# A change to a kernel

A Trainium2 kernel in raw Bass. Each change is traced through the code before it is run; then its result is given, and at the end why.

## The inputs

The reference program's inputs, by name, type and shape:

~~~text
x: float32 [8, 128, 512]
ctx_4096: float32 [8, 128, 512]
mask_BxSxS2_ff1: float32 [8, 128, 128]
L0_attn_Wq: float32 [512, 512]
L0_attn_bq: float32 [512]
L0_attn_Wk: float32 [512, 512]
L0_attn_bk: float32 [512]
L0_attn_Wv: float32 [512, 512]
L0_attn_bv: float32 [512]
L0_attn_Wo: float32 [512, 512]
L0_attn_bo: float32 [512]
L0_xattn_wq: float32 [512, 4096]
L0_xattn_wk: float32 [512, 1024]
L0_xattn_wv: float32 [512, 1024]
L0_xattn_wo: float32 [4096, 512]
L0_ffn_gate_qweight: int32 [64, 1376]
L0_ffn_gate_scales: float16 [4, 1376]
L0_ffn_gate_zeros: int32 [4, 172]
L0_ffn_up_qweight: int32 [64, 1376]
L0_ffn_up_scales: float16 [4, 1376]
L0_ffn_up_zeros: int32 [4, 172]
L0_ffn_down_qweight: int32 [172, 512]
L0_ffn_down_scales: float16 [11, 512]
L0_ffn_down_zeros: int32 [11, 64]
~~~

## The kernel

This version passes the check below. Parts that the changes do not touch are left out, as marked.

~~~python
from contextlib import ExitStack
import numpy as np
import concourse.bass as bass
from concourse import mybir
ALU = mybir.AluOpType
ACT = mybir.ActivationFunctionType
AX_X = mybir.AxisListType.X
F32 = mybir.dt.float32
F16 = mybir.dt.float16
BF16 = mybir.dt.bfloat16
I32 = mybir.dt.int32
U16 = mybir.dt.uint16
P = 128
NB, S, D = 8, 128, 512
# ... lines 15 to 18 left out
BH = HALF // S
# ... lines 20 to 23 left out
INTER, GS, PACK = 1376, 128, 8
NI = -(-INTER // P)
IPAD = NI * P
NR = 3 * NI
# ... lines 28 to 44 left out
T0 = STEPS1 + 6
IDLE = 16
STEPS = len(ORDER) * BH
END = T0 + STEPS
def fill_plan():
# ... lines 50 to 55 left out
    plan += [(T0, "o", (4,)), (T0, "o", (5,)), (T0 + 1, "o", (6,)), (T0 + 1, "o", (7,))]
    plan += [(T0 + 2, "k", (2,)), (T0 + 2, "t", (0, 4)), (T0 + 2, "t", (0, 5)), (T0 + 3, "t", (0, 6)), (T0 + 3, "t", (0, 7))]
    plan += [(T0 + 4, "q", (2, 0)), (T0 + 4, "q", (2, 1)), (T0 + 5, "q", (2, 2)), (T0 + 6, "q", (2, 3)), (T0 + 6, "v", (2,))]
    for block in range(3, len(ORDER)):
        s = T0 + BH * (block - 1) - 1
        plan += [(s, "q", (block, 0)), (s, "k", (block,)), (s + 1, "q", (block, 1)), (s + 2, "q", (block, 2)),
                 (s + 3, "q", (block, 3)), (s + 3 if block < len(ORDER) - 1 else s + 4, "v", (block,))]
    plan += [(END - 5, "t", (1, 0)), (END - 5, "t", (1, 1)), (END - 4, "t", (1, 2)), (END - 3, "t", (1, 3))]
# ... lines 64 to 73 left out
def find_fill(kind, *what):
    return FILLS.index(next(f for f in FILLS if f[1] == kind and f[2] == what))
# ... lines 76 to 83 left out
def weight_plan():
    qkv = {0: [39, 41, 42, 43, 44, 45], 1: [54, 55, 56, 57, 58, 59]}
    out = {0: [50, 52, 60, 61], 1: [T0 + 2, T0 + 3, T0 + 4, T0 + 5]}
    for g in range(2, G):
        s, room = FILLS[last_fill(g - 2)][0] + 1, FILLS[first_fill(g)][0] - FILLS[last_fill(g - 2)][0] - 1
        qkv[g] = [s + p for p in range(6)] if room >= 6 else [s, s, s + 1, s + 1, s + 2, s + 2]
        s = T0 + last_merge(g - 2) + 4
# ... lines 91 to 94 left out
X_SLOT = {0: 10, 1: 12, 2: 14, 3: 15}
CTX_SLOT = {(1, 0): 9, (1, 1): 11, (1, 2): 25, (1, 3): 29}
POOL_CTX_SLOT = {(0, 0): 25, (0, 1): 27, (0, 2): 29, (0, 3): 31}
WO1_SLOT = {0: 35, 1: 39, 2: 41, 3: 43}
TABLE_SLOT, MASK_SLOT, BIAS_SLOT, SCALES_SLOT = 18, 23, 17, 26
POOL_QKV, POOL_OUT = (0, 1), (0,)
APPLY_SLOT = {(0, b): FILLS[find_fill("o", b)][0] + 1 for b in range(NB)}
APPLY_SLOT.update({(1, b): T0 + BH * (BLOCK_OF[(G - 1, b // BH)]) + b % BH + 5 for b in range(NB)})
LATE_TURN = {APPLY_SLOT[(1, b)] + 1: b for b in range(BH, NB)}
NSPLIT = 4
CODED = [(i, h) for i in range(NSPLIT, NI) for h in range(NHALF)]
GATE_UP = [(i, 0) for i in range(NSPLIT)] + CODED
WOVEN = [(i, 1) for i in range(NSPLIT)]
PER_WOVEN = 3
CODE_BANK = 0, 1, 6, 7, 0, 1, 2, 3
WOVEN_BANK = 4, 5
GU_POS = {ih: n for n, ih in enumerate(GATE_UP)}
FIRST_LATE = min(n for n, (_, h) in enumerate(GATE_UP) if h == 1)
def is_coded(n):
    return GATE_UP[n][0] >= NSPLIT
def coded_before(n):
    return max(0, n - NSPLIT)
def woven_at(c, step):
# ... lines 118 to 125 stand in the diff
DOWN_CODES = (7, 8, 9, 10)
DOWN_SPLIT = tuple(i for i in range(NI) if i not in DOWN_CODES)
LAST_TILE = {b: max(v for v in range(STEPS) if ORDER[v // BH][1] * BH + v % BH == b) for b in range(NB)}
def decoder_kernel(nc, x, xT, ctxT, mask, wqT, wkT, wvT, woT, bq, bk, bv, bo, xwq, xwk, xwv, xwo,
                   fq, fs, fz, fc, stack_d, tables_d, ident_d, tri_d, cosq_d, sinq_d, cosk_d, sink_d, shq_d, shz_d, out):
    with ExitStack() as ctx:
        def sem(name):
            return ctx.enter_context(nc.semaphore(name))
        def sb(name, shape, dt, stack=ctx):
            return stack.enter_context(nc.sbuf_tensor(name, shape, dt))
        bank = [ctx.enter_context(nc.psum_tensor(f"bank{i}", [P, 512], F32)) for i in range(8)]
        res = sb("res", [P, NB, D], F32)
        aTh = sb("aTh", [P, NK, T], F16)
        aTl = sb("aTl", [P, NK, T], F16)
        prob = sb("prob", [P, 2, 512], F32)
        pT = sb("pT", [P, 2, 2, 512], F16)
        nmax = sb("nmax", [P, 2, 4], F32)
        ebias = sb("ebias", [P, 2, 4], F32)
        ident = sb("ident", [P, P], F32)
        identb = sb("identb", [P, P], BF16)
        tri = sb("tri", [P, P], BF16)
        mbias = sb("mbias", [P, NB, S], BF16)
        bcol = sb("bcol", [P, 3, NK], F32)
# ... lines 149 to 163 left out
        scol16 = sb("scol16", [P, (NI - NSPLIT) * 2 * NK], F16)
        scol = sb("scol", [P, NI - NSPLIT, 2, NK], F32)
# ... lines 166 to 207 left out
        tst = at(30, "tst", [P, 2, 2, 3 * D], F16)
        nib = at(42, "nib", [P, 3 * D], U16)
# ... lines 210 to 217 left out
        wdc = {i: at(wd_at[i], f"wdc{i}", [P, D], F16) for i in DOWN_CODES}
        wds = {i: at(wd_at[i] + 1, f"wds{i}", [P, D], F16) for i in DOWN_CODES}
        part = at(42, "part", [P, 2, len(DOWN_CODES), D], F32)
# ... lines 221 to 228 left out
        early_in, table_in, res_in, wo1_in, codes_tab_in = (
            sem("early_in"), sem("table_in"), sem("res_in"), sem("wo1_in"), sem("codes_tab_in"))
        w1_in, ctx_in, x_in = sem("w1_in"), [sem("ctx_in0"), sem("ctx_in1")], [sem(f"x_in{k}") for k in range(NK)]
        x_late, w1_first, bias_in = sem("x_late"), [sem(f"w1_first{i}") for i in range(6)], sem("bias_in")
        first_hi, first_lo, idle_zero, idle_done = sem("first_hi"), sem("first_lo"), sem("idle_zero"), sem("idle_done")
        xT_hi, xT_lo, cT_hi, cT_lo = sem("xT_hi"), sem("xT_lo"), sem("cT_hi"), sem("cT_lo")
        consts_ready, mask_ready, res_ready, zeroed, power_set = (
            sem("consts_ready"), sem("mask_ready"), sem("res_ready"), sem("zeroed"), sem("power_set"))
        scaled_bias, wo1_hi, wo1_ready = sem("scaled_bias"), sem("wo1_hi"), sem("wo1_ready")
        w1_hi, w1_lo = sem("w1_hi"), sem("w1_lo")
        piece_scaled, piece_hi = sem("piece_scaled"), sem("piece_hi")
        k1_psum, q1_psum, v1_psum = sem("k1_psum"), sem("q1_psum"), sem("v1_psum")
        k1_f32, q1_f32, v1_hi, v1_lo = sem("k1_f32"), sem("q1_f32"), sem("v1_hi"), sem("v1_lo")
        qk_hi, qk_lo = sem("qk_hi"), sem("qk_lo")
        k1_out, q1_out, stack_in = sem("k1_out"), sem("q1_out"), [sem("stack_in0"), sem("stack_in1")]
        s_psum, nmax_done, ebias_done, exp_done = sem("s_psum"), sem("nmax_done"), sem("ebias_done"), sem("exp_done")
        t_psum, pT_hi, pT_lo = sem("t_psum"), sem("pT_hi"), sem("pT_lo")
        pv_done, rden_done, onrm_done, oT_psum = sem("pv_done"), sem("rden_done"), sem("onrm_done"), sem("oT_psum")
        oT_hi, oT_lo = sem("oT_hi"), sem("oT_lo")
        ln_sum, ln_stat, ln_aggr, ln_ve, ln_rs, ln_out = (
            sem("ln_sum"), sem("ln_stat"), sem("ln_aggr"), sem("ln_ve"), sem("ln_rs"), sem("ln_out"))
        xt_hi, late_psum, late_hi, late_lo = sem("xt_hi"), sem("late_psum"), sem("late_hi"), sem("late_lo")
        xq_in, xkv_in, xo_in = sem("xq_in"), sem("xkv_in"), sem("xo_in")
        xq_hi, xq_lo, xo_hi, xo_lo = sem("xq_hi"), sem("xq_lo"), sem("xo_hi"), sem("xo_lo")
        fill_psum, fill_free, rope_rot, rope_hi, rope_lo = (
            sem("fill_psum"), sem("fill_free"), sem("rope_rot"), sem("rope_hi"), sem("rope_lo"))
        v2_hi = sem("v2_hi")
        c_seeded = sem("c_seeded")
        c_s, c_nmax, c_ebias, c_exp = sem("c_s"), sem("c_nmax"), sem("c_ebias"), sem("c_exp")
        c_dens, c_rden, c_pnrm, c_pn_hi, c_pn_lo = sem("c_dens"), sem("c_rden"), sem("c_pnrm"), sem("c_pn_hi"), sem("c_pn_lo")
        c_pT_in = [sem("c_pT_in0"), sem("c_pT_in1")]
        c_pv, c_o_hi, c_o_lo, c_wo, c_acc = sem("c_pv"), sem("c_o_hi"), sem("c_o_lo"), sem("c_wo"), sem("c_acc")
        tab_step, tab_ready, tab_out, codes_in = sem("tab_step"), sem("tab_ready"), sem("tab_out"), [sem("codes_in0"), sem("codes_in1")]
        f_nib, f_dif, f_deq, f_whi, f_wlo, f_dlo = (
# ... lines 263 to 270 stand in the diff
            sem("f_code"), sem("scol_ready"), sem("f_cb"), sem("f_left"), sem("f_sum"), [sem("f_total0"), sem("f_total1")])
        f_y, f_y16, out_done = sem("f_y"), sem("f_y16"), sem("out_done")
        def split_products(pe, out_ap, ah, al, bh, bl, first, last):
            pe.matmul(out_ap, ah, bh, start=first, stop=False)
            pe.matmul(out_ap, ah, bl, start=False, stop=False)
            return pe.matmul(out_ap, al, bh, start=False, stop=last)
        def rope_out(f):
            _, kind, what = FILLS[f]
            if kind == "k":
                return k2h[:, what[0] % 2, :], k2l[:, what[0] % 2, :]
            return q2h[:, what[0] % 2, what[1], :], q2l[:, what[0] % 2, what[1], :]
        def block_cols(n):
            half = ORDER[n][1]
            return slice(half * HALF, (half + 1) * HALF)
        def batch_of(v):
            return ORDER[v // BH][1] * BH + v % BH
        def proj_bank(j, which):
            return bank[(3 * j + "kqv".index(which)) % 2]
        def turn_bank(u):
            return bank[4 + 3 * (u % 2)]
        def part_bank(use):
            return bank[(0, 1, 6, 7, 2, 3)[use % 6]]
        def last_bank(m):
# ... lines 294 to 298 left out
        def _(sp):
# ... lines 300 to 340 left out
                if g >= 1:
                    sp.wait_ge(xq_lo, 6 * g)
                for dst, w in ((xks, xwk), (xvs, xwv)):
                    sp.dma_start(dst[:, :, :], w.rearrange("(k p) n -> p k n", p=P)[:, :, g * DK:(g + 1) * DK]).then_inc(xkv_in, 16)
            def load_o(g):
                if g == 0:
                    sp.wait_ge(wo1_ready, NK)
                    sp.wait_ge(mask_ready, 1)
                    sp.wait_ge(res_ready, NB)
                else:
                    sp.wait_ge(xo_lo, 4 * g)
                sp.dma_start(xos[:, :, :], xwo.rearrange("(h p) n -> p h n", p=P)[:, g * QH:(g + 1) * QH, :]).then_inc(xo_in, 16)
            def turn_probabilities(v):
                sp.wait_ge(c_pn_lo, v + 1)
                if v >= 2:
                    sp.wait_ge(c_pv, v - 1)
                else:
                    sp.wait_ge(pv_done, STEPS1)
                sp.dma_start_transpose(pT[:, v % 2, :, :].rearrange("p c (h q) -> p (c h) q", q=S),
                                       pn[:, v % 2, :, :].rearrange("p c k -> p (c k)")).then_inc(c_pT_in[v % 2], 16)
            def load_codes(i):
                if i == 0:
                    sp.wait_ge(fill_free, find_fill("o", NB - 1) + 1)
# ... lines 364 to 369 stand in the diff
                sp.dma_start(tst[:, i % 2, :, :],
                             tables_d[:, 3 * i:3 * i + 3, :].rearrange("t m n -> t (m n)").partition_broadcast(P)).then_inc(codes_in[i % 2], 16)
                if i in DOWN_CODES:
                    sp.wait_ge(c_wo, STEPS)
                    sp.dma_start(wds[i][:, :], tables_d[1, 3 * i + 2, :].partition_broadcast(P)).then_inc(scales_in, 16)
            def load_first_w1(c, i, w):
                sp.dma_start(w1s[c][:, i, :, :],
                             w.rearrange("(k p) n -> p k n", p=P)[:, :, c * P:(c + 1) * P]).then_inc(w1_first[3 * c + i], 16)
            def load_ctx(half):
                sp.dma_start(xs[half][:, :, :],
                             ctxT.rearrange("(k p) t -> p k t", p=P)[:, :, half * HALF:(half + 1) * HALF]).then_inc(ctx_in[half], 16)
            load_first_w1(0, 0, wkT)
            for k in range(NK):
                sp.dma_start(xs[0][:, k, :], xT[k * P:(k + 1) * P, 0:HALF]).then_inc(x_in[k], 16)
            load_first_w1(0, 1, wqT)
            load_first_w1(0, 2, wvT)
            for i, w in enumerate((wkT, wqT, wvT)):
                load_first_w1(1, i, w)
            for dst, src in ((ident, ident_d), (tri_f, tri_d)):
                sp.dma_start(dst[:, :], src).then_inc(early_in, 16)
            keep_first_keys()
            bring_keys(0)
            sp.wait_ge(stack_in[0], 144)
# ... lines 393 to 426 left out
            for t in range(STEPS1 - 8, END + 1):
                if 1 <= t - T0:
                    turn_probabilities(t - T0 - 1)
# ... lines 430 to 439 left out
            for i in range(len(LOAD_CODES), NI):
# ... lines 441 to 448 left out
        def _(pool):
# ... lines 450 to 455 left out
            def split_keys(j):
# ... lines 457 to 460 left out
                nc.gpsimd.tensor_tensor(k1l[:, :], qkf[:, 0, :], k1h[:, :], ALU.subtract).then_inc(qk_lo, 1)
            def split_queries(j):
# ... lines 463 to 466 left out
                nc.gpsimd.tensor_tensor(q1l[:, :], qkf[:, 1, :], q1h[:, :], ALU.subtract).then_inc(qk_lo, 1)
# ... lines 468 to 472 left out
            def split_piece(hi, lo, src, lo_done, e=E_W):
# ... lines 474 to 479 left out
                nc.gpsimd.tensor_tensor(lo, src, hi, ALU.subtract).then_inc(lo_done, 1)
# ... lines 481 to 521 left out
            def rotated_lo(f):
# ... lines 523 to 525 left out
                nc.gpsimd.tensor_tensor(lo, rot[:, r % 2, :], hi, ALU.subtract).then_inc(rope_lo, 1)
# ... lines 527 to 532 left out
            def p_lo(v):
                pool.wait_ge(c_pn_hi, v + 1)
                nc.gpsimd.tensor_tensor(pn[:, v % 2, 1, :], prob[:, v % 2, :], pn[:, v % 2, 0, :], ALU.subtract).then_inc(c_pn_lo, 1)
            def scale_codes(i):
                pool.wait_ge(f_dif, i + 1)
                if 2 <= i < NSPLIT + 2:
                    pool.wait_ge(f_wlo, i - 1)
                if 2 <= i < NSPLIT + 2:
                    pool.wait_ge(f_dlo, i - 1)
                elif i >= 2:
                    pool.wait_ge(f_whi, NSPLIT + i - 1)
                    pool.wait_ge(f_dlo_late, i - 1 - NSPLIT)
                w = slice(0 if i < NSPLIT else 2 * D, 3 * D)
                nc.gpsimd.tensor_tensor(deq[:, i % 2, w], dif[:, i % 2, w], tst[:, i % 2, 1, w], ALU.mult).then_inc(f_deq, 1)
            def add_left(n, m):
                pool.wait_ge(f_left, 4 * coded_before(n) + 2 * m + 2)
                nc.gpsimd.tensor_tensor(left[m][:, 0, :], left[m][:, 0, :], left[m][:, 1, :], ALU.add).then_inc(f_sum, 1)
            def inter_lo(n):
                i, half = GATE_UP[n]
                cols = slice(half * HALF, (half + 1) * HALF)
                pool.wait_ge(f_ihi, n + 1)
                nc.gpsimd.tensor_tensor(inl[i][:, cols], gated[:, n % 2, :], inh[i][:, cols],
                                        ALU.subtract).then_inc(f_ilo, 1)
            def woven_lo(j):
                i, half = WOVEN[j]
                cols = slice(half * HALF, (half + 1) * HALF)
                pool.wait_ge(w_ihi, j + 1)
                nc.gpsimd.tensor_tensor(inl[i][:, cols], gated_w[:, :], inh[i][:, cols], ALU.subtract).then_inc(w_ilo, 1)
# ... lines 561 to 566 stand in the diff
                    pool.wait_ge(f_part, len(DOWN_CODES) * b + 2 * p + 2)
                    nc.gpsimd.tensor_tensor(part[:, b % 2, 2 * p, :], part[:, b % 2, 2 * p, :], part[:, b % 2, 2 * p + 1, :],
                                            ALU.add).then_inc(f_pair, 1)
                pool.wait_ge(f_pair, pairs * (b + 1))
                nc.gpsimd.tensor_tensor(part[:, b % 2, 0, :], part[:, b % 2, 0, :], part[:, b % 2, 2, :], ALU.add).then_inc(f_parts, 1)
            def inverse_sd(e):
                pool.wait_ge(ln_aggr, e + 1)
                if e >= 3:
                    pool.wait_ge(ln_out, e - 2)
                nc.gpsimd.tensor_scalar(lnve[:, e % 3, :], lnmv[:, e % 3, 1:2], EPS, None, ALU.add).then_inc(ln_ve, 1)
                pool.wait_ge(ln_ve, e + 1)
                nc.gpsimd.tensor_tensor(lnrs[:, e % 3, :], lnve[:, e % 3, :], power[:, :], ALU.pow).then_inc(ln_rs, 1)
            def inverse_sds(layer, t):
                for (norm, b), slot in APPLY_SLOT.items():
                    if norm == layer and slot == t + 1:
                        inverse_sd(layer * NB + b)
            for t in range(FIRST, END + 7):
                j, n, v = t // TILES1, t % TILES1, t - T0
                if 0 < j + 2 < BLOCKS and n == 6:
                    split_keys(j + 2)
                if 0 < j + 1 < BLOCKS and n == 0:
                    split_queries(j + 1)
                inverse_sds(0, t - 1)
# ... lines 590 to 592 left out
                if 1 <= v <= STEPS and t - 1 not in CODES_SLOT.values():
# ... lines 594 to 602 left out
                        rotated_lo(f)
                for f in fills_at(t):
                    if f in ROPES:
                        rotation_sum(f)
                for i in CODES_SLOT:
                    if CODES_SLOT[i] == t:
                        if v < STEPS:
                            p_lo(v)
                        scale_codes(i)
                if t == SCALES_SLOT:
                    pool.wait_ge(table_in, 112)
                    nc.gpsimd.tensor_copy(scol[:, :, :, :].rearrange("p i m k -> p (i m k)"), scol16[:, :]).then_inc(scol_ready, 1)
                for n in GU_USE:
                    if GU_USE[n] == t and n + 1 < len(GU_USE):
                        inter_lo(n)
            for n in range(len(GU_USE), len(GATE_UP)):
                i, half = GATE_UP[n]
                add_left(n, 0)
                add_left(n, 1)
                if half == 1 and i in DOWN_SPLIT:
                    down_lo(i)
                inter_lo(n - 1)
                for j in woven_at(n - NSPLIT, 3):
# ... lines 626 to 631 stand in the diff
                if b + 1 < NB:
                    add_parts(b + 1)
                inverse_sd(2 * NB + b)
        @block.scalar
        def _(act):
            def split_hi(dst, src, e):
                return nc.scalar.activation(dst, src, ACT.Copy, scale=2.0 ** e)
            def w1_split_hi(c, i):
                if c < 2:
                    act.wait_ge(w1_first[3 * c + i], 16)
                elif i == 0:
                    act.wait_ge(w1_in, 48)
                split_hi(w1h[c][:, i, :, :], w1s[c % 2][:, i, :, :], E_W).then_inc(w1_hi, 1)
            def k1_out_f32(j):
                act.wait_ge(k1_psum, j + 1)
                if j == 1:
                    act.wait_ge(first_lo, 1)
                elif j >= 2:
                    act.wait_ge(qk_lo, 2 * j - 3)
                act.wait_ge(scaled_bias, 3)
                column = dict(scale=2.0 ** (E_QK - E_X - E_W), bias=bcols[:, 1, j % NK:j % NK + 1])
                if j == 0:
                    nc.scalar.activation(k1h[:, :], proj_bank(j, "k")[:, :], ACT.Identity, **column).then_inc(first_hi, 1)
# ... lines 655 to 692 left out
            def seed_mask(v):
# ... lines 694 to 698 left out
                nc.scalar.copy(bank[2 + v % 2][:, :].rearrange("p (h k) -> p h k", h=QH),
# ... lines 700 to 715 left out
            def rotated_hi(f):
# ... lines 717 to 721 left out
                nc.scalar.copy(hi, rot[:, r % 2, :]).then_inc(rope_hi, 1)
# ... lines 723 to 778 left out
            for t in range(FIRST, T0):
# ... lines 780 to 818 left out
                                                bias=ebias[:, v % 2, j:j + 1], scale=2.0 ** (-E_QK - E_Q2),
                                                accum_out=den2[:, v % 2, j:j + 1])
                last.then_inc(c_exp, 1)
                act.wait_ge(c_exp, v + 1)
                split_hi(dens[:, v % 2, :], den2[:, v % 2, :], -E_P).then_inc(c_dens, 1)
            def p_hi(v):
                act.wait_ge(c_pnrm, v + 1)
                if v >= 2:
                    act.wait_ge(c_pT_in[v % 2], 16 * (v // 2))
                nc.scalar.copy(pn[:, v % 2, 0, :], prob[:, v % 2, :]).then_inc(c_pn_hi, 1)
            def o_hi(v):
                act.wait_ge(c_pv, v + 1)
                if v >= 2:
                    act.wait_ge(c_wo, v - 1)
                split_hi(o2h[:, v % 2, :, :], bank[4 + v % 2][:, :].rearrange("p (h t) -> p h t", h=QH), -E_P).then_inc(c_o_hi, 1)
            def weights_hi(i):
                act.wait_ge(f_deq, i + 1)
                if i == 2:
                    act.wait_ge(xo_lo, QH * G)
                if i == 3:
                    act.wait_ge(rope_lo, len(ROPES))
                if i < NSPLIT:
                    nc.scalar.activation(wgh[i][:, :, :].rearrange("p m n -> p (m n)"), deq[:, i % 2, 0:2 * D],
# ... lines 842 to 847 stand in the diff
                if c == 0 and m + k == 0:
                    act.wait_ge(scol_ready, 1)
                if c >= 1 and k == 0:
                    act.wait_ge(f_total[m], 2 * c - 1)
                nc.scalar.activation(left[m][:, k, :], bank[CODE_BANK[4 * m + k]][:, :], ACT.Copy,
                                     scale=scol[:, i - NSPLIT, m, k:k + 1]).then_inc(f_left, 1)
            def gate_silu(n):
                if n >= 2:
                    act.wait_ge(f_ilo, n - 1)
                if is_coded(n):
                    act.wait_ge(f_total[0], 2 * coded_before(n) + 2)
                    src, e = total[0], -E_X
                else:
                    act.wait_ge(f_gate, n + 1)
                    src, e = bank[2 * (n % 2)], -E_X - E_W
                nc.scalar.activation(gated[:, n % 2, :], src[:, :], ACT.Silu, scale=2.0 ** e).then_inc(f_gated, 1)
            def woven_silu(j):
                act.wait_ge(w_gate, j + 1)
                if j >= 1:
                    act.wait_ge(w_ilo, j)
                nc.scalar.activation(gated_w[:, :], bank[WOVEN_BANK[0]][:, :], ACT.Silu,
                                     scale=2.0 ** (-E_X - E_W)).then_inc(w_gated, 1)
            def woven_hi(j):
# ... lines 871 to 873 left out
            def inter_hi(n):
                i, half = GATE_UP[n]
# ... lines 876 to 878 left out
            for t in range(T0, END + 7):
                v = t - T0
# ... lines 881 to 884 left out
                if v < STEPS:
                    exps(v)
                if v + 2 < STEPS:
                    seed_mask(v + 2)
                rotations(fills_at(t - 1)[1:])
                weight_pieces(t)
                bank_splits([f for f in fills_at(t)[:1] if FILLS[f][1] == "v"])
                if 2 <= v <= STEPS + 1:
                    o_hi(v - 2)
                bank_splits([f for f in fills_at(t)[:1] if FILLS[f][1] == "t" and f not in turned_first(t)])
                bank_splits(fills_at(t)[1:])
                if t in LATE_TURN:
                    late_turned_hi(LATE_TURN[t])
                for i in WEIGHTS_SLOT:
                    if WEIGHTS_SLOT[i] == t:
                        weights_hi(i)
                for n in GU_USE:
                    if GU_USE[n] == t:
                        gate_silu(n)
                        if n + 1 < len(GU_USE):
                            inter_hi(n)
            for n in range(len(GU_USE), len(GATE_UP)):
# ... lines 907 to 922 stand in the diff
        @block.vector
        def _(dve):
            def split_lo(dst, src, hi, e):
                return nc.vector.scalar_tensor_tensor(out=dst, in0=src, scalar=2.0 ** e, in1=hi,
                                                      op0=ALU.mult, op1=ALU.subtract)
            def w1_split_lo(c, i):
                dve.wait_ge(w1_hi, 3 * c + i + 1)
                split_lo(w1l[c][:, i, :, :], w1s[c % 2][:, i, :, :], w1h[c][:, i, :, :], E_W).then_inc(w1_lo, 1)
            def ctx_split(half, k):
                cols, pieces = slice(half * HALF, (half + 1) * HALF), list(CTX_SLOT).index((half, k)) + 1
                dve.wait_ge(ctx_in[half], 16)
                nc.vector.tensor_scalar(cTh[:, k, cols], xs[half][:, k, :], 2.0 ** E_X, None, ALU.mult).then_inc(cT_hi, 1)
                dve.wait_ge(cT_hi, pieces)
                split_lo(cTl[:, k, cols], xs[half][:, k, :], cTh[:, k, cols], E_X).then_inc(cT_lo, 1)
            def wo1_split(k):
                dve.wait_ge(wo1_in, 16)
                nc.vector.tensor_scalar(woTh[:, k, :], woTs[:, k, :], 2.0 ** E_W, None, ALU.mult).then_inc(wo1_hi, 1)
                dve.wait_ge(wo1_hi, k + 1)
                split_lo(woTl[:, k, :], woTs[:, k, :], woTh[:, k, :], E_W).then_inc(wo1_ready, 1)
            def v1_split_lo(j):
                dve.wait_ge(v1_hi, j + 1)
                split_lo(v1l[:, j % 2, :, :, :].rearrange("p b h d -> p (b h) d"),
# ... lines 945 to 968 left out
            def turned_out(j):
# ... lines 970 to 974 left out
                nc.vector.scalar_tensor_tensor(out=oTl[:, c, cols], in0=bank[6][:, :], scalar=bias, in1=oTh[:, c, cols],
                                               op0=ALU.add, op1=ALU.subtract).then_inc(oT_lo, 1)
# ... lines 977 to 987 left out
            def normalised(layer, b):
                e, r = layer * NB + b, res[:, b, :]
                dve.wait_ge(ln_rs, e + 1)
                nc.vector.tensor_scalar(r, r, lnmv[:, e % 3, 0:1], lnrs[:, e % 3, :], ALU.subtract,
# ... lines 992 to 1073 left out
                    dve.wait_ge(c_wo, v - 1)
                split_lo(o2l[:, v % 2, :, :], bank[4 + v % 2][:, :].rearrange("p (h t) -> p h t", h=QH), o2h[:, v % 2, :, :],
                         -E_P).then_inc(c_o_lo, 1)
            def add_out(v):
                r = res[:, batch_of(v), :]
                dve.wait_ge(c_wo, v + 1)
                if v < BH:
                    dve.wait_ge(ln_out, batch_of(v) + 1)
                nc.vector.scalar_tensor_tensor(out=r, in0=bank[6 + v % 2][:, :], scalar=2.0 ** (-E_V2 - E_W),
                                               in1=r, op0=ALU.mult, op1=ALU.add).then_inc(c_acc, 1)
            def table_shift():
                dve.wait_ge(codes_tab_in, 48)
                nc.vector.tensor_tensor(znb[:, :].rearrange("r (w j) -> r w j", j=PACK),
                                        tz[:, :].unsqueeze(2).to_broadcast([NR, D // PACK, PACK]),
                                        shz[0:NR, :].unsqueeze(1).to_broadcast([NR, D // PACK, PACK]),
                                        ALU.logical_shift_right).then_inc(tab_step, 1)
            def table_scales():
                nc.vector.tensor_scalar(sw[:, :], ts[:, :], 2.0 ** E_W, None, ALU.mult).then_inc(tab_ready, 1)
            def table_digits():
                dve.wait_ge(tab_step, 1)
                nc.vector.tensor_scalar(znb[:, :], znb[:, :], 15, None, ALU.bitwise_and).then_inc(tab_step, 1)
            def table_zeros():
                dve.wait_ge(tab_step, 2)
# ... lines 1097 to 1102 stand in the diff
                dve.wait_ge(f_nib, i + 1)
                if 2 <= i < DOWN_CODES[0] + 2:
                    dve.wait_ge(f_deq, i - 1)
                if i - 2 >= NSPLIT:
                    dve.wait_ge(f_cb, 8 * coded_before(GU_POS[(i - 2, 1)]) + 8)
                down_part, sums = slice(2 * D, 3 * D), slice(0, 3 * D)
                if i >= NSPLIT:
# ... lines 1110 to 1119 stand in the diff
                nc.vector.tensor_tensor(wgl[i][:, :, :].rearrange("p m n -> p (m n)"), deq[:, i % 2, 0:2 * D],
                                        wgh[i][:, :, :].rearrange("p m n -> p (m n)"), ALU.subtract).then_inc(f_wlo, 1)
                dve.wait_ge(f_whi, 2 * i + 2)
                nc.vector.tensor_tensor(wdl[i][:, :], deq[:, i % 2, 2 * D:], wdh[i][:, :], ALU.subtract).then_inc(f_dlo, 1)
            def add_bank(n, m, k):
                i, c, banks = GATE_UP[n][0], coded_before(n), 4 * m + k
                dve.wait_ge(f_cb, 8 * c + banks + 1)
                if k == 2:
                    dve.wait_ge(f_sum, 2 * c + m + 1)
                else:
                    dve.wait_ge(f_total[m], 2 * c + 1)
                nc.vector.scalar_tensor_tensor(out=total[m][:, :], in0=bank[CODE_BANK[banks]][:, :],
                                               scalar=scol[:, i - NSPLIT, m, k:k + 1],
                                               in1=(left[m][:, 0, :] if k == 2 else total[m][:, :]),
                                               op0=ALU.mult, op1=ALU.add).then_inc(f_total[m], 1)
            def gate_times_up(n):
                if is_coded(n):
                    dve.wait_ge(f_total[1], 2 * coded_before(n) + 2)
                    up, e = total[1], E_I - E_X
                else:
                    dve.wait_ge(f_up, n + 1)
                    up, e = bank[2 * (n % 2) + 1], E_I - E_X - E_W
                dve.wait_ge(f_gated, n + 1)
# ... lines 1143 to 1151 left out
            def first_split_lo(i):
# ... lines 1153 to 1155 left out
                nc.vector.tensor_tensor(dst[:, :], qkf[:, i, :], hi[:, :], ALU.subtract).then_inc(first_lo, 1)
# ... lines 1157 to 1161 left out
            for t in range(FIRST, T0):
# ... lines 1163 to 1205 left out
            for t in range(T0, END + 7):
                v = t - T0
                if 4 <= v < STEPS + 4:
                    add_out(v - 4)
                if v < STEPS:
                    row_max(v)
                if 4 <= v < STEPS + 4 and LAST_TILE[batch_of(v - 4)] == v - 4:
                    statistics(1, batch_of(v - 4))
                weight_pieces(t - 1)
                apply_norms(t)
                early = [f for f in fills_at(t)[:1] if f in ROPES] + turned_first(t)
                for f in early:
                    consume(f)
                if v < STEPS:
                    row_sum_inverse(v)
                for f in fills_at(t)[:1]:
                    if f not in early:
                        consume(f)
                if 2 <= v <= STEPS + 1:
                    o_lo(v - 2)
                for f in fills_at(t)[1:]:
                    consume(f)
                if t in LATE_TURN:
                    late_turned_lo(LATE_TURN[t])
# ... lines 1230 to 1237 stand in the diff
                        gate_times_up(n)
            def finish(n):
                add_bank(n, 1, 2)
                add_bank(n, 1, 3)
                gate_times_up(n)
            def woven_times_up(j):
                dve.wait_ge(w_up, j + 1)
                dve.wait_ge(w_gated, j + 1)
                nc.vector.scalar_tensor_tensor(out=gated_w[:, :], in0=bank[WOVEN_BANK[1]][:, :], scalar=2.0 ** (E_I - E_X - E_W),
                                               in1=gated_w[:, :], op0=ALU.mult, op1=ALU.mult).then_inc(w_inter, 1)
            for n in range(len(GU_USE), len(GATE_UP)):
                i, half = GATE_UP[n]
                if n > len(GU_USE):
                    finish(n - 1)
                for j in woven_at(n - NSPLIT, 3):
                    woven_times_up(j)
                add_bank(n, 0, 2)
                add_bank(n, 0, 3)
                if half == 0 and len(CODES_SLOT) <= i + 1 < NI:
                    differences(i + 1)
                if half == 1 and len(CODES_SLOT) <= i + 2 < NI:
                    digits(i + 2)
            finish(len(GATE_UP) - 1)
            def scale_part(b, e):
                use = len(DOWN_CODES) * b + e
                dve.wait_ge(f_yc, use + 1)
                if use == 0:
                    dve.wait_ge(scales_in, 16 * len(DOWN_CODES))
                nc.vector.scalar_tensor_tensor(out=part[:, b % 2, e, :], in0=part_bank(use)[:, :], scalar=2.0 ** (-E_I - E_W),
                                               in1=wds[DOWN_CODES[e]][:, :], op0=ALU.mult, op1=ALU.mult).then_inc(f_part, 1)
            def add_ffn(b):
                dve.wait_ge(f_y, b + 1)
                dve.wait_ge(f_parts, b + 1)
# ... lines 1271 to 1274 left out
            for b in range(2):
                for e in range(len(DOWN_CODES)):
                    scale_part(b, e)
            def add_ffn_half(b, m):
                cols = slice(m * D // 2, (m + 1) * D // 2)
                dve.wait_ge(f_y, b + 1 + m)
                if m == 0:
                    dve.wait_ge(f_parts, b + 1)
# ... lines 1283 to 1288 left out
            def normalised_half(b, m):
                e, r = 2 * NB + b, res[:, b, m * D // 2:(m + 1) * D // 2]
                dve.wait_ge(ln_rs, e + 1)
                nc.vector.tensor_scalar(r, r, lnmv[:, e % 3, 0:1], lnrs[:, e % 3, :], ALU.subtract,
                                        ALU.mult).then_inc(ln_out, 1)
            for b in range(NB - 1):
                add_ffn(b)
                statistics(2, b)
                if b + 2 < NB:
                    for e in range(len(DOWN_CODES)):
# ... lines 1299 to 1309 left out
        def _(pe):
# ... lines 1311 to 1494 left out
            def gate_or_up(n, m):
                i, half = GATE_UP[n]
# ... lines 1497 to 1519 left out
            def woven_product(q):
                j, m, k, part = q // 24, q // 12 % 2, q // 3 % 4, q % 3
                i, half = WOVEN[j]
                if q % 24 == 0:
                    pe.wait_ge(f_wlo, i + 1)
                if q % 12 == 0 and j >= 1:
                    pe.wait_ge((w_gated, w_inter)[m], j)
                w, x = (wgh, wgl)[part == 2][i][:, m, k * P:(k + 1) * P], (aTh, aTl)[part == 1]
                last = pe_.matmul(bank[WOVEN_BANK[m]][:, :], w, x[:, k, half * HALF:(half + 1) * HALF],
                                  start=(q % 12 == 0), stop=(q % 12 == 11))
                if q % 12 == 11:
                    last.then_inc((w_gate, w_up)[m], 1)
            def coded_gate_up(n):
                c, (i, half) = n - NSPLIT, GATE_UP[n]
                cols = slice(half * HALF, (half + 1) * HALF)
                pe.wait_ge(f_code, i - NSPLIT + 1)
                if n == FIRST_LATE:
                    pe.wait_ge(late_lo, BH)
                for p in range(8):
                    bank_free(c, p)
                    dst, w, k = bank[CODE_BANK[p]][:, :], dif[:, i % 2, p * P:(p + 1) * P], p % 4
                    pe_.matmul(dst, w, aTh[:, k, cols], start=True, stop=False)
                    pe_.matmul(dst, w, aTl[:, k, cols], start=False, stop=True).then_inc(f_cb, 1)
# ... lines 1543 to 1550 stand in the diff
                    pe.wait_ge(f_dcode, len(DOWN_CODES))
                    pe.wait_ge(late_lo, BH)
                for e, k in enumerate(DOWN_CODES):
                    use = len(DOWN_CODES) * b + e
                    if use < 2:
                        pe.wait_ge(f_left, 4 * len(CODED) - 1 + use)
                    elif use < 4:
                        pe.wait_ge(f_total[0], 2 * len(CODED) - 3 + use)
                    elif use < 6:
# ... lines 1560 to 1565 stand in the diff
            def down(b):
                if b == 0:
                    pe.wait_ge(f_ilo, GU_POS[(DOWN_SPLIT[-1], 0)] + 1)
                    pe.wait_ge(f_dlo, NSPLIT)
                    pe.wait_ge(f_dlo_late, len(DOWN_SPLIT) - NSPLIT)
                if b < 2:
                    pe.wait_ge((w_gated, w_inter)[b], len(WOVEN))
                else:
                    pe.wait_ge(f_y16, b - 1)
                for k in DOWN_SPLIT:
                    if k == DOWN_SPLIT[3] and b == 0:
                        down_codes(0)
                    if k == DOWN_SPLIT[5 if b == 0 else 3] and b + 1 < NB:
                        down_codes(b + 1)
                    last = split_products(pe_, bank[WOVEN_BANK[b % 2]][:, :], inh[k][:, b * S:(b + 1) * S], inl[k][:, b * S:(b + 1) * S],
                                          wdh[k][:, :], wdl[k][:, :], k == DOWN_SPLIT[0], k == DOWN_SPLIT[-1])
                last.then_inc(f_y, 1)
            def down_last():
                b = NB - 1
                pe.wait_ge(f_y16, b - 1)
                pe.wait_ge(f_part, len(DOWN_CODES) * b - 1)
                for m in range(2):
                    cols = slice(m * D // 2, (m + 1) * D // 2)
# ... lines 1589 to 1597 left out
            for t in range(FIRST, T0):
# ... lines 1599 to 1617 left out
            for t in range(T0, END + 7):
                v = t - T0
# ... lines 1620 to 1643 left out
            for n in range(len(GU_USE), len(GATE_UP)):
# ... lines 1645 to 1664 left out
def layout(inputs):
# ... lines 1666 to 1678 left out
    def k_tiles(v, n):
        return wide(v, NI * n).reshape(NK, -1, NI, n).transpose(2, 1, 0, 3).reshape(NI, -1, NK * n)
# ... lines 1681 to 1687 left out
    fq.append(q.reshape(NI, P, D))
# ... lines 1689 to 1691 left out
    r["fc"] = np.stack(fs[:2], 1).reshape(NI, 2, NK, P)[NSPLIT:].transpose(3, 0, 1, 2).reshape(P, -1)
# ... lines 1693 to 1713 left out
~~~

## The check

Each version is built for the chip and then run in the instruction-level simulator with its race detector on. The run must end, and the outputs must be finite and agree with the reference within bounds. A version can fail by a data race, a semaphore race, a deadlock, NaN or inf, wrong values, a read of memory that it has not written, or a refusal by the build. The simulator fills memory that was never written with NaN and refuses most reads of bytes that still belong to an earlier tile.

## Change 1, to the kernel above

~~~diff
--- before.py
+++ after.py
@@ -118,8 +118,9 @@
     j = (c - 1 - step) // PER_WOVEN
     return [j] if 0 <= j < len(WOVEN) and (c - 1 - step) % PER_WOVEN == 0 else []
 EARLY_GU = {END - 2: 0, END: 1, END + 2: 2, END + 4: 3}
-CODES_SLOT = {0: T0 + 20, 1: T0 + 48, 2: T0 + 49, 3: T0 + 53, 4: T0 + 62, 5: END + 4}
-WEIGHTS_SLOT = {0: T0 + 22, 1: T0 + 50, 2: T0 + 56, 3: T0 + 61}
+CODES_SLOT = {0: T0 + 26, 1: T0 + 50, 2: T0 + 54, 3: T0 + 57, 4: T0 + 62, 5: END + 4}
+DIGITS_SLOT = {**CODES_SLOT, 3: T0 + 55}
+WEIGHTS_SLOT = {0: T0 + 34, 1: T0 + 51, 2: T0 + 56, 3: T0 + 61}
 LOAD_CODES = {0: T0 + 4, 1: T0 + 6}
 LOAD_CODES.update({i + 2: slot + 1 for i, slot in CODES_SLOT.items() if slot < T0 + 60})
 GU_USE = {0: END - 1, 1: END + 1, 2: END + 4, 3: END + 5}
@@ -263,8 +264,8 @@
             sem("f_nib"), sem("f_dif"), sem("f_deq"), sem("f_whi"), sem("f_wlo"), sem("f_dlo"))
         f_gate, f_up, f_gated, f_inter, f_ihi, f_ilo = (
             sem("f_gate"), sem("f_up"), sem("f_gated"), sem("f_inter"), sem("f_ihi"), sem("f_ilo"))
-        f_dcode, scales_in, f_yc, f_part, f_pair, f_parts = (
-            sem("f_dcode"), sem("scales_in"), sem("f_yc"), sem("f_part"), sem("f_pair"), sem("f_parts"))
+        f_dcast, f_dcode, scales_in, f_yc, f_part, f_pair, f_parts = (
+            sem("f_dcast"), sem("f_dcode"), sem("scales_in"), sem("f_yc"), sem("f_part"), sem("f_pair"), sem("f_parts"))
         w_gate, w_up, w_gated, w_inter, w_ihi, w_ilo, f_dlo_late = (
             sem("w_gate"), sem("w_up"), sem("w_gated"), sem("w_inter"), sem("w_ihi"), sem("w_ilo"), sem("f_dlo_late"))
         f_code, scol_ready, f_cb, f_left, f_sum, f_total = (
@@ -364,6 +365,7 @@
                 if 2 <= i < DOWN_CODES[0] + 2:
                     sp.wait_ge(f_deq, i - 1)
                 if i - 2 in DOWN_CODES:
+                    sp.wait_ge(f_code, i - 2 - NSPLIT + 1)
                     sp.wait_ge(f_dcode, DOWN_CODES.index(i - 2) + 1)
                 sp.dma_start(qst[:, i % 2, :].rearrange("p (m n) -> p m n", m=3),
                              fq[i].rearrange("m p n -> p m n")).then_inc(codes_in[i % 2], 16)
@@ -561,6 +563,9 @@
             def down_lo(i):
                 pool.wait_ge(f_whi, NSPLIT + i + 1)
                 nc.gpsimd.tensor_tensor(wdl[i][:, :], deq[:, i % 2, 2 * D:], wdh[i][:, :], ALU.subtract).then_inc(f_dlo_late, 1)
+            def down_codes(i):
+                pool.wait_ge(f_dcast, DOWN_CODES.index(i) + 1)
+                nc.gpsimd.tensor_tensor(wdc[i][:, :], wdc[i][:, :], tst[:, i % 2, 0, 2 * D:3 * D], ALU.subtract).then_inc(f_dcode, 1)
             def add_parts(b):
                 pairs = len(DOWN_CODES) // 2
                 for p in range(pairs):
@@ -626,6 +631,8 @@
                     woven_lo(j)
                 if half == 0 and len(CODES_SLOT) <= i + 1 < DOWN_CODES[0]:
                     scale_codes(i + 1)
+                if half == 0 and i + 1 in DOWN_CODES:
+                    down_codes(i + 1)
             inter_lo(len(GATE_UP) - 1)
             add_parts(0)
             for b in range(NB):
@@ -842,6 +849,9 @@
                                          ACT.Copy).then_inc(f_whi, 1)
                 if i in DOWN_SPLIT:
                     nc.scalar.activation(wdh[i][:, :], deq[:, i % 2, 2 * D:], ACT.Copy).then_inc(f_whi, 1)
+            def digits_cast(i):
+                act.wait_ge(f_nib, i + 1)
+                nc.scalar.copy(wdc[i][:, :], nib[:, 2 * D:3 * D]).then_inc(f_dcast, 1)
             def leave_bank(n, m, k):
                 i, c = GATE_UP[n][0], coded_before(n)
                 act.wait_ge(f_cb, 8 * c + 4 * m + k + 1)
@@ -907,16 +917,20 @@
                 i, half = GATE_UP[n]
                 leave_bank(n, 0, 0)
                 leave_bank(n, 0, 1)
+                if n > len(GU_USE):
+                    gate_silu(n - 1)
+                leave_bank(n, 1, 0)
+                leave_bank(n, 1, 1)
                 for j in woven_at(n - NSPLIT, 2):
                     woven_silu(j)
-                leave_bank(n, 1, 0)
-                leave_bank(n, 1, 1)
                 inter_hi(n - 1)
                 for j in woven_at(n - NSPLIT, 3):
                     woven_hi(j)
                 if half == 0 and i in DOWN_SPLIT:
                     weights_hi(i)
-                gate_silu(n)
+                if half == 0 and i + 1 in DOWN_CODES:
+                    digits_cast(i + 1)
+            gate_silu(len(GATE_UP) - 1)
             inter_hi(len(GATE_UP) - 1)
             act.wait_ge(ln_out, 3 * NB + 1)
             act.dma_start(out[NB - 1, :, D // 2:D], res[:, NB - 1, D // 2:D]).then_inc(out_done, 16)
@@ -1097,6 +1111,8 @@
                 nc.vector.tensor_scalar(z1[:, :], znb[:, :], 1.0, None, ALU.add).then_inc(tab_ready, 1)
             def digits(i):
                 dve.wait_ge(codes_in[i % 2], 32 * (i // 2 + 1))
+                if i - 1 in DOWN_CODES:
+                    dve.wait_ge(f_dcast, DOWN_CODES.index(i - 1) + 1)
                 nc.vector.tensor_scalar(nib[:, :], qst[:, i % 2, :], shq[:, 0:1], 15, ALU.logical_shift_right,
                                         ALU.bitwise_and).then_inc(f_nib, 1)
             def differences(i):
@@ -1110,10 +1126,7 @@
                     gu = slice(0, 2 * D)
                     nc.vector.tensor_tensor(dif[:, i % 2, gu], nib[:, gu], tst[:, i % 2, 0, gu], ALU.subtract).then_inc(f_code, 1)
                     sums = down_part
-                if i in DOWN_CODES:
-                    nc.vector.tensor_tensor(wdc[i][:, :], nib[:, down_part], tst[:, i % 2, 0, down_part],
-                                            ALU.subtract).then_inc(f_dcode, 1)
-                else:
+                if i not in DOWN_CODES:
                     nc.vector.tensor_tensor(dif[:, i % 2, sums], nib[:, sums], tst[:, i % 2, 0, sums], ALU.subtract).then_inc(f_dif, 1)
             def weights_lo(i):
                 dve.wait_ge(f_whi, 2 * i + 1)
@@ -1230,8 +1243,9 @@
                 for i in CODES_SLOT:
                     if WEIGHTS_SLOT.get(i) == t:
                         weights_lo(i)
+                    if DIGITS_SLOT[i] == t:
+                        digits(i)
                     if CODES_SLOT[i] == t:
-                        digits(i)
                         differences(i)
                 for n in GU_USE:
                     if GU_USE[n] == t:
@@ -1543,8 +1557,6 @@
                     if 1 <= c <= PER_WOVEN * len(WOVEN):
                         woven_product(8 * (c - 1) + p)
             def down_codes(b):
-                if b % BH == 0:
-                    pe.wait_ge(f_ilo, GU_POS[(NI - 1, b // BH)] + 1)
                 if b == BH:
                     pe.wait_ge(w_ilo, len(WOVEN))
                 if b == 0:
@@ -1560,6 +1572,8 @@
                         pe.wait_ge(f_total[1], 2 * len(CODED))
                     if use >= 6:
                         pe.wait_ge(f_part, use - 5)
+                    if b % BH == 0:
+                        pe.wait_ge(f_ilo, GU_POS[(k, b // BH)] + 1)
                     dst, ti = part_bank(use)[:, :], slice(b * S, (b + 1) * S)
                     pe_.matmul(dst, inh[k][:, ti], wdc[k][:, :], start=True, stop=False)
                     pe_.matmul(dst, inl[k][:, ti], wdc[k][:, :], start=False, stop=True).then_inc(f_yc, 1)
~~~

### Trace

1. The diff in order.
- Slot tables: `CODES_SLOT` and `WEIGHTS_SLOT` change, `DIGITS_SLOT` is new, and `LOAD_CODES` follows from them.
- Semaphores: `f_dcast` is new.
- SP `load_codes`: an extra `f_code` wait guards `qst`/`tst`.
- Pool: new `down_codes(i)` subtracts in place in `wdc[i]`, reads `tst` and increments `f_dcode`. It is called in the late loop.
- Scalar: new `digits_cast(i)` goes from `nib` to `wdc[i]`. `gate_silu` moves to the next iteration, between the two `leave_bank` pairs, and `woven_silu` follows the second pair.
- Vector: `digits` waits `f_dcast`, the `wdc` write goes, and the slot loop calls `digits` by `DIGITS_SLOT`.
- PE: the `f_ilo` wait moves into the loop over k.

2. Constants. NI = 11, NSPLIT = 4, `DOWN_CODES` 7..10. `GATE_UP` has 18 entries: n=4 is (4,0), n=8 is (6,0), n=10 is (7,0), n=17 is (10,1). The late loops run n = 4..17 with c = n-4.

3. Slots. Does the single `nib` survive the split of `digits` from `differences`? Vector order is digits/differences(2) at T0+54, digits(3) at T0+55, differences(3) at T0+57, digits(4) at T0+62. Each `differences` precedes the next `digits`, and `f_nib` still counts by i.
Loads fall at T0+27 (i=2), +51 (3), +55 (4), +58 (5). They wait for `f_deq` 1, 2, 3, 4, produced by Pool in slots 26, 50, 54, 57. digits(3) at +55 needs load 3 from +51. The order holds.

4. `deq` reuse. scale_codes(2) at +54 waits `f_wlo` and `f_dlo` 1, from weights_lo(0) at +34. scale_codes(3) at +57 waits 2, from +51. scale_codes(4) at +62 waits 3, from +56. scale_codes(5) at END+4 waits 4, from +61. Each producer slot is earlier.
weights_hi(1) at +51 waits `f_deq` 2. Pool in slot 50 runs p_lo(50) first, which waits `c_pn_hi` 51. The `p_hi` call site is left out; the old table already placed `p_lo(v)` ahead of such scales, and weights_hi stands late in Scalar's slot 51. No printed line closes a cycle.
With adjacent or separated slots, `t - 1 not in CODES_SLOT.values()` still prevents a second p_lo.

5. Writers of `wdc`. For i=7: digits(7) is issued by Vector at n=7. digits_cast(7) is issued by Scalar at n=8 and waits `f_nib` 8. Pool down_codes(7) at n=8 waits `f_dcast` 1. PE waits `f_dcode` 4. The chain cast, subtract, matmul is semaphore-ordered.
The last, i=10: digits at n=13, cast at n=14, subtract at n=14. Casts for 7, 8, 9, 10 come at n=8, 10, 12, 14, matching index+1 each time.

6. Can `nib` be overwritten under the cast? digits(8) at Vector n=9 waits `f_dcast` 1, digits(9) at n=11 waits 2, digits(10) at n=13 waits 3. The required casts are at Scalar n=8, 10, 12. The Vector reader `differences` is now the gate/up part only, and before the next digits Vector waits in finish(n-1) for `f_total[1]` from its own later `add_bank`. Closed.

7. Can `tst` be overwritten under Pool? load_codes(9) now waits `f_code` 4 (tiles 4, 5, 6, 7) and `f_dcode` 1. These cover the Vector reads of `nib`/`tst` and the Pool read. `qst` is covered because f_code for 7 follows `f_nib` 8.
Pool's own view of the DMA: f_dcast follows f_nib, which follows `codes_in`, whose 32 per tile include both loads. load_codes(8) keeps `f_deq` 7, from scale_codes(6) at Pool n=6.

8. `part` is at 42 like `nib`. Could scale_part overwrite `nib` while Scalar reads it? scale_part waits `f_yc`, PE issued that after `f_dcode` 4, and all four casts precede that. Late Pool `deq` readers (down_lo(6), n=9) precede down_codes(7..10) subtractions only in queue order, but PE's down(0) also waits `f_dlo_late` 3. Closed.
What lay at `wd_at` before is left out. Scalar at n=8 has passed `f_cb` beyond 32, `f_ilo` 6 and `f_nib` 8, so PE, Pool and Vector are all past the attention phase.

9. Operand legality. Cast: U16 SBUF to F16 SBUF on ScalarE, codes 0..15 exact through fp32. Subtract on Pool: F16 SBUF operands, small integers, exact in F16. Neither touches PSUM. The Trainium skill's page on ScalarE gives fp32 internal compute and does not list uint16 input; a refusal is only a small doubt.

10. Moved silu. Does add_bank(n,0,2) overwrite `total[0]` before gate_silu(n-1) reads it? Vector iteration n first runs finish(n-1), whose gate_times_up waits `f_gated` n. For n=5 that is gate_silu(4) done before add_bank(5,0,2). For n=17 it is gate_silu(16). At n=4 there is neither a finish nor a delayed silu, as 3 was done in the slots. The last is gate_silu(17) after the loop, matched by finish(17). Each index occurs once.

11. Deadlock in that order? Scalar n: leave(n,0,0..1) needs PE p=0,1 and `f_total[0]` 2c-1, from Vector n-1. gate_silu(n-1) needs `f_total[0]` 2c, from Vector n-1, and `f_ilo` n-2, from Pool iteration n-2. leave(n,1,0) needs `f_total[1]` 2c-1, made by finish(n-1)'s add_bank before it waits f_gated. inter_hi(n-1) then follows gate_times_up(n-1).
PE p=4 reuses bank 0, released by leave(n,0,0), which is still ahead of the silu. No cycle appears. `bank_free` is left out, but the f_left order is unchanged.

12. Woven part. w_gate for j=0 comes at q=11, c=2; silu at c=3; PE q=24 at c=4 waits `w_gated` 1. Scalar c=3 requires only PE c=3, p=4,5 before that silu. q=36 at c=5 waits `w_inter` 1, from Vector c=4, whose finish needs gate_silu in Scalar c=4. For j=3: silu at c=12, product at c=13. Both progress.

13. PE waits. For b=0 the loop waits `f_ilo` 11, 13, 15, 17 for k=7..10, exactly GU_POS+1. For b=4 it waits 12, 14, 16, 18. Batches 1..3 and 5..7 read the same halves. down(4)'s tiles 4..6 need 10 at most, already covered by down_codes(4) in down(3). `f_ilo` implies inh is written through `f_ihi`. `f_ilo` 17 is inter_lo(16) in Pool n=17, independent of the final silu.

14. Weighing. The riskiest new access is Scalar's read of the single `nib` against Vector's next digits; `dve.wait_ge(f_dcast, DOWN_CODES.index(i - 1) + 1)` closes it. Next is the later `gate_silu`, closed by `f_gated` in finish. Remaining doubt lies in left-out slot code and the uint16 cast. The forecast is a pass.

Verdict before the run: it passes the check (chance of passing: 85 in 100).

### Result

The version passed the check. It also gave the right result on a Trainium2 chip.

## Why change 1 passed

A near version failed with a data race:

~~~text
RaceCondition: Single-core race (core 0)
WRITE(tst) without proper synchronization with prior op READ(tst) which is DVE instruction #961, but this WRITE is only synchronized with DVE instructions through #958. The current op is SDMA packets on HWDGE queue of SP (qSPDynamicHW) engines 0,1,2,3,4,5,6,7,8,9,10,11,12,13,14,15 (#252 on engine 0).
Prior Instruction I-6727 : DVE TensorTensor wait:S[f_cb]>=32 out=[dt.float16@dif_set+1536:[[3072, 128], [1, 1024]]] in=[dt.uint16@nib_set:[[1536, 128], [1, 1024]], dt.float16@tst_set+3072:[[6144, 128], [1, 1024]]] op=AluOpType.subtract  update:S[f_code]++1
[cut]
~~~

From that version to this one:

~~~diff
--- before.py
+++ after.py
@@ -366,4 +366,5 @@
                     sp.wait_ge(f_deq, i - 1)
                 if i - 2 in DOWN_CODES:
+                    sp.wait_ge(f_code, i - 2 - NSPLIT + 1)
                     sp.wait_ge(f_dcode, DOWN_CODES.index(i - 2) + 1)
                 sp.dma_start(qst[:, i % 2, :].rearrange("p (m n) -> p m n", m=3),
~~~

The most fragile place is the `tst` slot that `load_codes(9)` overwrites. Before the change, Vector wrote `wdc[7]` and incremented `f_dcode` after the gate/up subtract, on the same in-order queue. `f_dcode` 1 therefore covered both Vector reads of `tst`.

The change moves that increment to Pool. Pool's `down_codes(7)` waits for `f_dcast` 1, whose cast waits for `f_nib` 8. That chain starts at `digits(7)` and bypasses `differences(7)`. The added `sp.wait_ge(f_code, i - 2 - NSPLIT + 1)` asks for `f_code` 4, which the gate/up subtract of tile 7 increments.

The near version lacks only this line. Its message names a Vector subtract of `nib` and `tst`, with `S[f_cb]>=32`, that updates `f_code`. For i=7 the wait is 8·3+8 = 32, and `dif_set+1536` is the odd slot, so the read is `differences(7)`. The overwriting DMA is likely the `tst` load of tile 9. It was synchronized with DVE only through #958, while the read is #961. #958 is later than `digits(7)`: two `add_bank(8, 0, ...)` calls stand just before `differences(7)`, so it is likely `woven_times_up(0)`, which Scalar's `woven_hi(0)` follows ahead of the cast.

The rule comes from the message and the code: a slot's refill must be ordered after every reader, and a semaphore passed on from an earlier instruction does not cover a later one. Against Scalar's cast, `nib` is kept whole by the `f_dcast` wait in `digits`.

The trace in hindsight. The forecast was right. Step 7 decided it: it took `f_code` 4 for the Vector reads and `f_dcode` 1 for the Pool read, and the near version shows that the `f_code` wait is needed beside the `f_dcode` wait. Step 8 has one false detail: `down_lo(6)` runs in Pool's n=9 and `down_codes(7)` in n=8, so it precedes only the subtractions for tiles 8 to 10. The `f_dlo_late` 3 wait in `down(0)`, which step 8 also names, covers it. The pass settles step 9's doubt about the uint16 cast on ScalarE, for the build, the simulator and the chip. Steps 3, 4, 8 and 11 leaned partly on left-out lines: the earlier slot code, the `p_hi` call site, what lay at `wd_at`, and `bank_free`. The pass shows no failure there. The step 14 ranking put the `nib` overwrite first; the near run shows the `tst` refill was at least as exposed.

To carry over. When a semaphore increment moves to another engine, list every read that the old increment covered through queue order, and check that the new chain starts after each of them or that a separate wait covers it.
